# A change to a kernel

A Trainium2 kernel in raw Bass. Each change is traced through the code before it is run; then its result is given, and at the end why.

## The inputs

From the reference program:

~~~python
kernel_name = 'mk_gnn_resnorm_d4_gnn_r32_5a0b48'
~~~

The reference program's inputs, by name, type and shape:

~~~text
x: float32 [3125, 64]
src: int32 [53125]
dst: int32 [53125]
edge_attr_64: float32 [53125, 64]
edge_weight: float32 [53125]
edge_weight_n2: float32 [53125]
L0_gnn_W1: float32 [64, 256]
L0_gnn_a1_src: float32 [8, 32]
L0_gnn_a1_dst: float32 [8, 32]
L0_gnn_b1: float32 [256]
L0_gnn_W2: float32 [256, 64]
L0_gnn_a2_src: float32 [1, 64]
L0_gnn_a2_dst: float32 [1, 64]
L0_gnn_b2: float32 [64]
L1_gnn_Wn: float32 [64, 64]
L1_gnn_bn: float32 [64]
L1_gnn_We1: float32 [64, 64]
L1_gnn_be1: float32 [64]
L1_gnn_We2: float32 [64, 64]
L1_gnn_be2: float32 [64]
L1_gnn_Wc: float32 [64, 64]
L1_gnn_bc: float32 [64]
L1_gnn_Wp: float32 [64, 64]
L1_gnn_bp: float32 [64]
L2_gnn_l1_wq: float32 [64, 128]
L2_gnn_l1_bq: float32 [128]
L2_gnn_l1_wk: float32 [64, 128]
L2_gnn_l1_bk: float32 [128]
L2_gnn_l1_wv: float32 [64, 128]
L2_gnn_l1_bv: float32 [128]
L2_gnn_l1_ws: float32 [64, 64]
L2_gnn_l1_bs: float32 [64]
L2_gnn_l2_wq: float32 [64, 128]
L2_gnn_l2_bq: float32 [128]
L2_gnn_l2_wk: float32 [64, 128]
L2_gnn_l2_bk: float32 [128]
L2_gnn_l2_wv: float32 [64, 128]
L2_gnn_l2_bv: float32 [128]
L2_gnn_l2_ws: float32 [64, 64]
L2_gnn_l2_bs: float32 [64]
L3_gnn_W_low: float32 [64, 64]
L3_gnn_W_high: float32 [64, 64]
L3_gnn_W_mlp: float32 [64, 64]
L3_gnn_av_low: float32 [64, 1]
L3_gnn_av_high: float32 [64, 1]
L3_gnn_av_mlp: float32 [64, 1]
L3_gnn_att_vec: float32 [3, 3]
~~~

## The kernel

This version passes the check below. Parts that the changes do not touch are left out, as marked.

~~~python
from contextlib import ExitStack
import concourse.bass as bass
from concourse import mybir
P = 128
N, D, E = 3125, 64, 53125
KN = -(-N // P)
NPAD = KN * P
T = -(-E // P)
T += -T % 8
EPAD = T * P
G = 8
RING = 4
STEPS = T + KN - 1
S = STEPS + -STEPS % (G * RING)
# ... lines 15 to 21 stand in the diff
U = X1 + 1
PER_BANK = 512 // U
HEADS, HID = 8, 32
BIG = 1e30
LOG2 = 0.6931471805599453
EPS = 1e-5
assert T % C == 0 and S % C == 0 and SP <= P and S <= 512
F32 = mybir.dt.float32
I32 = mybir.dt.int32
ALU = mybir.AluOpType
ACT = mybir.ActivationFunctionType
AX = mybir.AxisListType.X
class Signal:
    def __init__(self, handle):
        self.sem, self.base = handle, 0
def build(nc, a, out):
    with ExitStack() as ctx:
        def sb(name, shape, dt=F32):
            return ctx.enter_context(nc.sbuf_tensor(name, shape, dt))
        def sem(name):
            return ctx.enter_context(nc.semaphore(name))
        ps = ctx.enter_context(nc.psum_tensor("ps", [P, 8, 512], F32))
# ... lines 44 to 122 left out
        def dense_programs(sources, weights, dest):
# ... lines 124 to 156 left out
            def scalar(act):
                for n, (i, nj) in enumerate(blocks):
# ... lines 159 to 165 left out
            def vector(dve):
                for n, (i, nj) in enumerate(blocks):
# ... lines 168 to 178 left out
        def on_vector(steps, scalar=()):
            with nc.Block() as block:
# ... lines 181 to 190 left out
                if scalar:
                    @block.scalar
                    def _(act):
                        for n, run in enumerate(scalar):
# ... lines 195 to 254 left out
        def load_steps(of, engine, at, n):
            return nc.values_load_multi_w_load_instructions(
                some(of, at, n), engines=(engine,), min_val=0, max_val=KN - 1 if of is step_i else 4 * 512 - U,
# ... lines 258 to 272 left out
        def aggregate(H, weight, gather=None, loops=None):
            W, F = (P, X1) if H == 1 else (D, D)
            acc = view(arena, 3584, KN, H * W)
            at = 3584 + KN * H * W
            oh, messages = view(arena, at, 2 * G, P), view(arena, at + 2 * G * P, 2 * G, H * W)
            ready, done = sem_take("messages_ready"), sem_take("batch_multiplied")
            onehot_ready = sem_take("onehots_ready")
            by_pool = gather is None
            def multiply(eng, par, b):
                to = messages[:, par * G:(par + 1) * G, :]
# ... lines 283 to 286 left out
            def await_half(eng, b):
                if not isinstance(b, int) or b >= 2:
                    eng.wait_ge(done, b - 1)
            with nc.Block() as block:
# ... lines 291 to 300 left out
                if gather is not None:
# ... lines 302 to 311 left out
                def _(pe):
                    frame_sums(True)
                    with pe.Fori(0, NG // 2) as r:
                        for par in range(2):
# ... lines 316 to 319 left out
                            for j in range(G):
                                last = add_step(blocks[j] * P,
                                                oh[:, par * G + j, :], messages[:, par * G + j, :])
                            last.then_inc(done, 1)
                    frame_sums(False).then_inc(done, 1)
                @block.vector
                def _(dve):
                    def build(par, b):
                        await_half(dve, b)
                        if loops is not None:
                            V.tensor_copy(messages[:, par * G:(par + 1) * G, X1:X1 + 1], some(loops, b * G, G))
                        V.tensor_tensor(oh[:, par * G:(par + 1) * G, :], lane[:, :].unsqueeze(1).to_broadcast([P, G, P]),
                                        some(dsel, b * G, G).unsqueeze(2).to_broadcast([P, G, P]),
                                        ALU.is_equal).then_inc(onehot_ready, 1)
                        if gather is not None:
# ... lines 335 to 337 left out
                    if H == 1:
                        Vector(dve)[V.memset(messages, 0.0)]
# ... lines 340 to 344 left out
                    dve.wait_ge(done, NG + 1)
                    take_sums(acc)
            return acc
        def attend(table, H, tab, hid, chunks, first=None, keep=False):
            dot = hid is None
            F = 2 * X1 if dot else H * hid
            W = F if dot else F + 2 * H
            width = D if dot else F + H
            RW = X1 if dot else W
            two = H < 8
            held = 40 if dot else REAL if two else 12
            xr = view(x_all, 0, held * G, RW)
            if dot:
# ... lines 358 to 360 left out
            halves = view(sums_in, sums_at, 2 if two else 1, KN * W)
            sum_of = [halves[:, k % (2 if two else 1), :].rearrange("p (k w) -> p k w", w=W) for k in range(2)]
            LATE = 2 if two else 1
            SLOTS = 3
            at = 3250 if dot else 6800
            ohT, oh = view(arena, at, SLOTS, G * P), view(arena, at + SLOTS * G * P, 2, G * P)
            if dot:
                messages, prod = view(work, 0, 2, G, W), view(x_all, sums_at + 2 * KN * W, G, W)
# ... lines 369 to 372 left out
            sc = view(score, 0, S, H) if dot else None
            at = S * H if dot else 3 * P
# ... lines 375 to 381 left out
            if dot:
# ... lines 383 to 388 left out
            STEP_BANK, BANKS = (4, 3) if dot else (2, 3)
            SOFT = 7 if dot else 5
            ENDS = 2 * P if dot else 0
            CARRY = ENDS + 240
            SPREAD = CARRY + 2 * H + 1
            def score_place(h):
                return SOFT + h // 4, (h % 4) * P
            def weight_place(h, n):
                return SOFT, (h * P if dot else h * n)
            gathered = [sem_take("gathered") for _ in range(8)]
            oh_in = [sem_take("onehots_in") for _ in range(2)]
            ohT_in = [sem_take("onehotsT_in") for _ in range(SLOTS)]
            oh_made, ohT_made, measured = sem_take("onehots_made"), sem_take("onehotsT_made"), sem_take("distances_made")
            oh_kept = [sem_take("onehots_kept") for _ in range(2)]
            ohT_kept = [sem_take("onehotsT_kept") for _ in range(SLOTS)]
            rows_in, flags_in = sem_take("chain_rows_in"), sem_take("flags_in")
            given, multiplied, scored = sem_take("dst_rows_ready"), sem_take("dst_rows_multiplied"), sem_take("scored")
            messages_ready, done, summed = sem_take("messages_ready"), sem_take("step_multiplied"), sem_take("step_summed")
            second_ready, weights_in = sem_take("second_head_ready"), sem_take("weights_taken")
            bent, scores_out, scores_in = sem_take("scores_bent"), sem_take("scores_turned"), sem_take("scores_taken")
            scanned, ends_out = sem_take("scanned"), sem_take("ends_turned")
# ... lines 410 to 443 stand in the diff
                def _(pool):
                    for g in range(REAL):
                        if g >= 8:
                            pool.wait_ge(gathered[g % 8], 16 * G * (g // 8))
                        if g >= held:
                            pool.wait_ge(done, G * (g - held + 1))
                        for j in range(G):
                            n = g * G + j
                            pool.indirect_dma_start(
                                out=xr[:, n % (held * G), 0:width], out_offset=None, in_=table,
                                in_offset=bass.IndirectOffsetOnAxis(ap=src_i[:, n:n + 1], axis=0),
                            ).then_inc(gathered[g % 8], 16)
                @block.sync
                def _(sp):
                    def load_T(g):
                        what = onehotT_dram[g] if dot else dst_dram[g * G:(g + 1) * G, :].rearrange("s e -> (s e)").partition_broadcast(P)
                        sp.dma_start(ohT[:, g % SLOTS, :], what).then_inc(ohT_in[g % SLOTS], 16)
                    def load_one(g):
                        sp.dma_start(oh[:, g % 2, :], onehot_dram[g]).then_inc(oh_in[g % 2], 16)
                    def load_flags(c):
                        lo, n = chunks[c][0] * G, (chunks[c][1] - chunks[c][0]) * G
                        for k, at in enumerate((flag_f, flag_b)):
                            sp.dma_start(at[0:n], flags_dram[k, lo:lo + n, :].unsqueeze(1).to_broadcast([n, H, P])).then_inc(flags_in, 16)
                        for k, at in enumerate((in_first, in_last)):
                            sp.dma_start(at[0:n], flags_dram[k + 2, lo:lo + n, :]).then_inc(flags_in, 16)
                    for g in range(SLOTS):
                        load_T(g)
                    sp.dma_start(rows.rearrange("p n s -> p (n s)"), rows_dram[0:H, :]).then_inc(rows_in, 16)
                    load_flags(0)
                    if dot:
                        for g in range(2):
                            load_one(g)
                    for what, n in order():
                        if what == "scores":
                            if keep:
                                sp.wait_ge(ohT_made, n + 1)
                                sp.dma_start(onehotT_dram[n], ohT[:, n % SLOTS, :]).then_inc(ohT_kept[n % SLOTS], 16)
                            was = n - 1
                            if was >= 0 and was + SLOTS < REAL:
                                sp.wait_ge(given, was + 1)
                                if keep:
# ... lines 485 to 495 stand in the diff
                    if keep:
                        for k in range(SLOTS):
                            sp.wait_ge(ohT_kept[k], 16 * len(range(k, REAL, SLOTS)))
                        for k in range(2):
                            sp.wait_ge(oh_kept[k], 16 * len(range(k, REAL, 2)))
                @block.tensor
                def _(pe):
                    def scores(g):
                        blocks = load_steps(step_i, mybir.EngineType.PE, g * G, G)
                        if dot:
                            pe.wait_ge(ohT_in[g % SLOTS], 16 * (g // SLOTS + 1))
                            if g:
                                pe.wait_ge(multiplied, g)
                        else:
                            pe.wait_ge(ohT_made, g + 1)
                            if g >= 2:
                                pe.wait_ge(scored, g - 1)
                        for j in range(G):
                            at = (ps[:, j // 2, (j % 2) * 256:(j % 2) * 256 + F] if dot else ps[:, g % 2, j * H:(j + 1) * H])
                            last = nc.tensor.matmul(at, ohT[:, g % SLOTS, j * P:(j + 1) * P],
                                                    tab[:, bass.ds(blocks[j], 1), :].rearrange("p a f -> p (a f)"),
                                                    start=True, stop=True)
                        last.then_inc(given, 1)
                    def softmax(c, k):
                        lo, hi = chunks[c][0] * G, chunks[c][1] * G
                        n = hi - lo
                        if k == 0:
                            pe.wait_ge(bent, c + 1)
                            for h in range(H):
                                b, at = score_place(h)
                                here = lo % (held * G)
                                from_ = sc[:, lo:hi, h] if dot else xr[:, here:here + n, F + h]
                                last = nc.tensor.transpose(ps[0:n, b, at:at + P], from_, ident[:, :])
                            last.then_inc(scores_out, 1)
                        if k == 1:
                            pe.wait_ge(scanned, c + 1)
                            for m, at in enumerate((P - 1, 0)):
                                last = nc.tensor.transpose(ps[0:H, 7, ENDS + m * 120:ENDS + m * 120 + n], bwd[0:n, :, at], ident[0:n, 0:n])
                            last.then_inc(ends_out, 1)
                        if k == 2:
                            pe.wait_ge(chained, c + 1)
                            if not dot:
                                nc.tensor.transpose(ps[0:n, 7, CARRY + 2 * H:CARRY + 2 * H + 1], rows[0:1, 1, lo + 1:hi + 1], ident[0:1, 0:1])
                            for m, row in enumerate((run, back)):
                                last = nc.tensor.transpose(ps[0:n, 7, CARRY + m * H:CARRY + (m + 1) * H], row[:, 0:n], ident[0:H, 0:H])
                            last.then_inc(carries_out, 1)
                        if k == 3:
                            pe.wait_ge(exped, c + 1)
                            for h in range(H):
                                b, at = weight_place(h, n)
                                last = nc.tensor.transpose(ps[:, b, at:at + n], scT[0:n, h, :], ident[0:n, 0:n])
                            if not dot:
                                pe.wait_ge(top_ready, c + 1)
                                for h in range(H):
                                    last = nc.tensor.transpose(ps[:, SOFT + 1, h * n:(h + 1) * n], fwd[0:n, h, :], ident[0:n, 0:n])
                            last.then_inc(weights_out, 1)
                    def sums(s):
                        if dot:
                            pe.wait_ge(oh_in[s % 2], 16 * (s // 2 + 1))
                            pe.wait_ge(second_ready, s + 1)
                        else:
                            pe.wait_ge(oh_made, s + 1)
                        if s in starts and s:
                            pe.wait_ge(weights_in, starts.index(s) + 1)
                            nc.tensor.matmul(ps[:, 7, SPREAD:SPREAD + H + 1], oh[0:1, s % 2, 0:P], factor,
                                             start=True, stop=True).then_inc(factor_out, 1)
                        if two:
                            pe.wait_ge(messages_ready, s + 1)
                        for j in range(G):
                            n = s * G + j
                            if not two:
                                pe.wait_ge(messages_ready, n + 1)
                            if n >= BANKS:
                                pe.wait_ge(summed, n + 2 - BANKS)
                            row = messages[:, s % 2, j, :] if dot else xr[:, n % (held * G), :]
                            nc.tensor.matmul(ps[:, STEP_BANK + n % BANKS, 0:W], oh[:, s % 2, j * P:(j + 1) * P], row,
                                             start=True, stop=True).then_inc(done, 1)
                    if first is not None:
                        first[0](pe)
                        pe.wait_ge(taken.sem, taken.base)
                    for what, n in order():
                        if what == "scores":
                            scores(n)
# ... lines 579 to 585 stand in the diff
                        act.wait_ge(ohT_in[g % SLOTS], 16 * (g // SLOTS + 1))
                        nc.scalar.activation(ohT[:, g % SLOTS, :], ohT[:, g % SLOTS, :], ACT.Abs, bias=minus_lane[:, :]).then_inc(measured, 1)
                        act.wait_ge(measured, count_measured())
                        nc.scalar.activation(ohT[:, g % SLOTS, :], ohT[:, g % SLOTS, :], ACT.Relu, bias=1.0, scale=-1.0).then_inc(ohT_made, 1)
                    made = [0]
                    def count_measured():
                        made[0] += 1
                        return made[0]
                    def second_head(s):
                        c = [k for k, (lo, hi) in enumerate(chunks) if lo <= s < hi][0]
                        act.wait_ge(weights_in, c + 1)
                        if s >= 2:
                            act.wait_ge(done, (s - 1) * G)
                        for j in range(G):
                            n = s * G + j
                            last = nc.scalar.activation(messages[:, s % 2, j, X1:2 * X1], xr[:, n % (held * G), :], ACT.Copy,
                                                        scale=sc[:, n, 1:2])
                        last.then_inc(second_ready, 1)
                    def softmax(c, k):
                        n = (chunks[c][1] - chunks[c][0]) * G
                        if k == 0:
                            act.wait_ge(scores_out, c + 1)
                            for b in range(-(-H // 4)):
                                w = min(4, H - 4 * b)
                                last = nc.scalar.copy(scT[0:n, 4 * b:4 * b + w, :].rearrange("p h e -> p (h e)"), ps[0:n, SOFT + b, 0:w * P])
                            last.then_inc(scores_in, 1)
                        if k == 3:
                            act.wait_ge(centred, c + 1)
                            if c:
                                nc.scalar.activation(factor[:, 0:H], factor[:, 0:H], ACT.Exp)
                            nc.scalar.activation(scT[0:n], scT[0:n], ACT.Exp).then_inc(exped, 1)
                    if first is not None:
                        first[1](act)
                    for what, n in order():
                        if what == "scores" and not dot:
# ... lines 621 to 626 stand in the diff
                def _(dve):
                    v = Vector(dve)
                    def here(g):
                        return xr[:, g % held * G:(g % held + 1) * G, :]
                    def scores(g):
                        dve.wait_ge(given, g + 1)
                        dve.wait_ge(gathered[g % 8], 16 * G * (g // 8 + 1))
                        if not dot:
                            at = here(g)[:, :, F:F + H]
                            V.tensor_tensor(at, at, ps[:, g % 2, 0:G * H].rearrange("p (j h) -> p j h", h=H), ALU.add).then_inc(scored, 1)
                            return
                        if g:
                            dve.wait_ge(scored, g)
                        for j in range(2):
                            last = V.tensor_tensor(
                                prod.rearrange("p (b j) (h x) -> p b j h x", j=2, h=H)[:, :, j],
                                ps[:, 0:4, j * 256:j * 256 + F].rearrange("p b (h x) -> p b h x", h=H),
# ... lines 644 to 649 stand in the diff
                    def softmax(c, k):
                        lo, hi = chunks[c][0] * G, chunks[c][1] * G
                        n = hi - lo
                        start = lo % (held * G)
                        def flat(x, n):
                            return x[0:n].rearrange("p h e -> p (h e)")
                        def all_heads(flag):
                            return flag.unsqueeze(1).to_broadcast([n, H, P])
                        if k == 0:
                            dve.wait_ge(scored, chunks[c][1])
                            if dot:
                                dve.nop().then_inc(bent, 1)
                            else:
                                part = xr[:, start:start + n, F:F + H]
                                V.scalar_tensor_tensor(out=part, in0=part, scalar=0.2, in1=part, op0=ALU.mult, op1=ALU.max).then_inc(bent, 1)
                        if k == 1:
                            dve.wait_ge(flags_in, 64 * (c + 1))
                            dve.wait_ge(scores_in, c + 1)
                            v[V.tensor_tensor_scan(flat(fwd, n), flat(flag_f, n), flat(scT, n), -BIG, ALU.add, ALU.max)]
                            V.tensor_tensor_scan(flat(bwd, n)[:, ::-1], flat(flag_b, n)[:, ::-1], flat(fwd, n)[:, ::-1],
                                                 -BIG, ALU.add, ALU.max).then_inc(scanned, 1)
                        if k == 2:
                            dve.wait_ge(ends_out, c + 1)
                            v[V.tensor_copy(head[:, 0:n], ps[0:H, 7, ENDS + 120:ENDS + 120 + n])]
                            v[V.tensor_copy(tail[:, lo:hi], ps[0:H, 7, ENDS:ENDS + n])]
                            if c == 0:
                                dve.wait_ge(rows_in, 16)
                            v[V.tensor_tensor_scan(tail[:, lo:hi], rows[:, 0, lo:hi], tail[:, lo:hi],
                                                   tail[:, lo - 1:lo] if c else -BIG, ALU.add, ALU.max)]
                            V.memset(back[:, n - 1:n], -BIG)
                            v[V.tensor_tensor_scan(head[:, 0:n][:, ::-1], rows[:, 2, lo:hi][:, ::-1], head[:, 0:n][:, ::-1],
                                                   -BIG, ALU.add, ALU.max)]
                            if c:
                                V.tensor_tensor(run[:, 0:n], tail[:, lo - 1:hi - 1], rows[:, 1, lo:hi], ALU.add)
# ... lines 684 to 686 left out
                            V.tensor_tensor(back[:, 0:n - 1], head[:, 1:n], rows[:, 1, lo + 1:hi], ALU.add).then_inc(chained, 1)
                        if k == 3:
                            dve.wait_ge(carries_out, c + 1)
                            v[V.tensor_copy(carry[0:n], ps[0:n, 7, CARRY:CARRY + 2 * H].rearrange("p (k h) -> p k h", k=2))]
                            if not dot:
                                v[V.tensor_scalar(is_last[0:n], flag_b[0:n, 0, :], 0.0, None, ALU.is_lt)]
                                v[V.tensor_scalar(is_last[0:n, P - 1:P], ps[0:n, 7, CARRY + 2 * H:CARRY + 2 * H + 1], -0.5 * BIG, None, ALU.is_lt)]
                            for m, mask in enumerate((in_first, in_last)):
                                if H == 8:
                                    v[V.tensor_tensor(wide[0:n], all_heads(mask[0:n]), carry[0:n, m, :].unsqueeze(2).to_broadcast([n, H, P]), ALU.add)]
                                    v[V.tensor_tensor(bwd[0:n], bwd[0:n], wide[0:n], ALU.max)]
                                    continue
# ... lines 699 to 704 left out
                            V.tensor_tensor(scT[0:n], scT[0:n], bwd[0:n], ALU.subtract).then_inc(centred, 1)
                            if not dot:
                                V.tensor_tensor(fwd[0:n], bwd[0:n], all_heads(is_last[0:n]), ALU.mult).then_inc(top_ready, 1)
                            dve.nop().then_inc(flags_used, 1)
                        if k == 4:
                            dve.wait_ge(weights_out, c + 1)
                            if dot:
                                v[V.tensor_copy(sc[:, lo:hi, :].rearrange("p s h -> p h s"),
# ... lines 713 to 718 left out
                            dve.nop().then_inc(weights_in, 1)
                    def onehots(s):
                        if s >= 2:
                            dve.wait_ge(done, (s - 1) * G)
                            if keep:
                                dve.wait_ge(oh_kept[s % 2], 16 * (s // 2))
                        V.tensor_tensor(oh[:, s % 2, :].rearrange("p (j e) -> p j e", j=G), lane[:, :].unsqueeze(1).to_broadcast([P, G, P]),
                                        dsel[:, s * G:(s + 1) * G].unsqueeze(2).to_broadcast([P, G, P]),
                                        ALU.is_equal).then_inc(oh_made, 1)
                    def messages_of(s):
                        if not dot:
                            onehots(s)
                        if dot:
                            if s >= 2:
                                dve.wait_ge(done, (s - 1) * G)
                            V.tensor_tensor(messages[:, s % 2, :, 0:X1], here(s), sc[:, s * G:(s + 1) * G, 0:1].to_broadcast([P, G, X1]),
                                            ALU.mult).then_inc(messages_ready, 1)
                        elif two:
                            at = here(s)[:, :, 0:F]
                            V.tensor_tensor(at, at, here(s)[:, :, F:F + 1].to_broadcast([P, G, F]), ALU.mult).then_inc(messages_ready, 1)
                    def scale_step(n):
# ... lines 740 to 746 stand in the diff
                                scale_step(s * G + j)
                        if s in starts and s:
                            dve.wait_ge(factor_out, starts.index(s))
                            dve.wait_ge(summed, s * G + 1)
                            v[V.tensor_scalar(kept, ps[:, 7, SPREAD + H:SPREAD + H + 1], -1.0, 1.0, ALU.mult, ALU.add)]
                            v[V.tensor_tensor(spread, ps[:, 7, SPREAD:SPREAD + H], kept.to_broadcast([P, H]), ALU.add)]
                            n = 2 if two else 1
                            block_of = halves.rearrange("p t (k w) -> p t k w", w=W)[:, :, bass.ds(blocks[0], 1), :]
                            if dot:
                                at = block_of.rearrange("p t a (h x) -> p t (a h) x", h=H)
                                v[V.tensor_tensor(at, at, spread.unsqueeze(1).unsqueeze(3).to_broadcast([P, n, H, X1]), ALU.mult)]
                            else:
                                at = block_of[:, :, :, 0:F].rearrange("p t a (h x) -> p t (a h) x", h=H)
                                v[V.tensor_tensor(at, at, spread.unsqueeze(1).unsqueeze(3).to_broadcast([P, n, H, hid]), ALU.mult)]
                                at = block_of[:, :, :, F:F + H].rearrange("p t a h -> p t (a h)")
                                v[V.tensor_tensor(at, at, spread.unsqueeze(1).to_broadcast([P, n, H]), ALU.mult)]
                        for j in range(G):
                            n = s * G + j
                            if not two and j + 2 < G:
                                scale_step(n + 2)
                            dve.wait_ge(done, n + 1)
# ... lines 768 to 773 stand in the diff
                    V.memset(halves, 0.0).then_inc(summed, 1)
                    if dot:
                        v[V.memset(xr[:, :, D:X1], 1.0)]
# ... lines 777 to 788 stand in the diff
            return sum_of[0]
        def add_self_loop(H, acc, own, row, dest, work_at):
            F = row.shape[2]
            none, tot = view(work_at, 0, KN, H), view(work_at, KN * H, KN, H)
            pair = view(work_at, 2 * KN * H, 2, KN, H)
            sums, den, top = acc[:, :, 0:F], acc[:, :, F:F + H], acc[:, :, F + H:F + 2 * H]
            sums4, row4, dest4 = (x.rearrange("p k (h c) -> p k h c", h=H) for x in (sums, row, dest))
            def steps(v, ask):
                v[V.tensor_scalar(none, den, 0.0, None, ALU.is_gt)]
                v[V.tensor_tensor(top, top, none, ALU.mult)]
                v[V.tensor_scalar(none, none, -1.0, BIG, ALU.add, ALU.mult)]
                v[V.tensor_tensor(top, top, none, ALU.add)]
                v[V.tensor_tensor(tot, top, own, ALU.max)]
                v[V.tensor_tensor(pair[:, 0], top, tot, ALU.subtract)]
                v[V.tensor_tensor(pair[:, 1], own, tot, ALU.subtract)]
                ask()
                v[V.tensor_tensor(tot, den, pair[:, 0], ALU.mult)]
                v[V.tensor_tensor(tot, tot, pair[:, 1], ALU.add)]
                v[V.tensor_scalar(tot, tot, 1e-16, None, ALU.add)]
                v[V.reciprocal(tot, tot)]
                v[V.tensor_tensor(pair, pair, tot.unsqueeze(1).to_broadcast([P, 2, KN, H]), ALU.mult)]
# ... lines 810 to 814 left out
        def order_edges(raw_i, next_i, raw_f, rows, ea_sorted, raw_sorted):
            NB = -(-NPAD // 512)
            oh, node_no, start, work = (view(x_all, n * NPAD, NPAD) for n in range(4))
# ... lines 818 to 855 left out
            with nc.Block() as block:
# ... lines 857 to 864 left out
                def _(pe):
                    def by_bank(start, stop):
                        for n in range(NB):
                            w = min(512, NPAD - n * 512)
                            last = nc.tensor.matmul(ps[:, n, 0:w], ones, oh[:, n * 512:n * 512 + w], start=start, stop=stop)
# ... lines 870 to 898 left out
                def _(dve):
                    v = Vector(dve)
                    def onehots(t):
                        return V.tensor_tensor(oh, node_no, some(raw_f[:, 0, :], t, 1).to_broadcast([P, NPAD]), ALU.is_equal)
                    link = sem_take("tile_chain")
                    LINKS = 12
                    with if_unsorted(dve):
# ... lines 906 to 913 left out
                        V.memset(oh, 1.0).then_inc(link, 1)
# ... lines 915 to 918 left out
                        V.tensor_tensor_scan(start, oh, work, 0.0, ALU.mult, ALU.add).then_inc(link, 1)
# ... lines 920 to 923 left out
                        with dve.Fori(0, T) as t:
# ... lines 925 to 930 left out
                            then(3, V.tensor_tensor(work, oh, start, ALU.mult))
# ... lines 932 to 1012 left out
        dst_dram = nc.dram_tensor("dst_in_block", (S, P), F32).ap()
# ... lines 1014 to 1033 left out
        ends = view(x_all, 11100, 2, HEADS)
        dstT_steps = view(x_all, 17500, C, P)[0:SP]
        place, bank = view(x_all, 16500, S)[0:1], view(x_all, 17000, S)[0:1]
        with nc.Block() as block:
            @block.vector
            def _(dve):
                v = Vector(dve)
                v[V.memset(ones, 1.0)]
                v[V.tensor_copy(ends[:, 0, :], ident[:, 0:1].to_broadcast([P, HEADS]))]
                v[V.tensor_copy(ends[:, 1, :], ident[:, P - 1:P].to_broadcast([P, HEADS]))]
# ... lines 1044 to 1096 left out
            def _(pe):
# ... lines 1098 to 1116 left out
                for n in range(2):
                    last = nc.tensor.matmul(ps[0:HEADS, 6 + n, 0:S], ends[:, n, :], key, start=True, stop=True)
# ... lines 1119 to 1162 left out
        def table(name, width):
            return nc.dram_tensor(name, (NPAD, width), F32).ap()
# ... lines 1165 to 1169 left out
        F = HEADS * HID
# ... lines 1171 to 1194 left out
        onehot_dram = nc.dram_tensor("onehots", (REAL, P, G * P), F32).ap()
        onehotT_dram = nc.dram_tensor("onehots_turned", (REAL, P, G * P), F32).ap()
# ... lines 1197 to 1238 left out
        acc = attend(table1, 1, tab1, D, CHUNKS, keep=True)
# ... lines 1240 to 1269 left out
        onehot_ready, done = sem_take("onehots_ready"), sem_take("group_multiplied")
# ... lines 1271 to 1283 left out
        with nc.Block() as block:
# ... lines 1285 to 1307 left out
            def inside(g, lo=0, hi=NG):
                return not isinstance(g, int) or lo <= g < hi
# ... lines 1310 to 1318 left out
            def _(pe):
                def body(g, r, slot):
# ... lines 1321 to 1332 left out
                    if inside(g - 1):
# ... lines 1334 to 1339 left out
                        last.then_inc(done, 1)
# ... lines 1341 to 1344 left out
                frame_sums(False, narrow=True).then_inc(done, 1)
# ... lines 1346 to 1367 left out
            def _(dve):
# ... lines 1369 to 1374 left out
                def body(g, r, slot):
# ... lines 1376 to 1392 left out
                    if inside(g):
                        if not isinstance(g, int) or g >= 2:
                            dve.wait_ge(done, g - 1)
# ... lines 1396 to 1401 left out
                dve.wait_ge(done, NG + 1)
# ... lines 1403 to 1430 left out
        for n, (tab_dram, cur) in enumerate(((table3, xs[:, :, :]), (table4, state))):
# ... lines 1432 to 1451 left out
            acc = attend(tab_dram, 2, tab, None, CHUNKS, dense_programs([cur], [kq], tab))
            recycle()
            agg = view(x_all, 0, KN, 2 * X1)
            def steps(v, ask):
                sums = acc.rearrange("p k (h x) -> p k h x", h=2)
                inv = small[:, 0:2 * KN].rearrange("p (k h) -> p k h", h=2)
                v[V.tensor_scalar(inv, sums[:, :, :, D], 1e-16, None, ALU.add)]
                v[V.reciprocal(inv, inv)]
                v[V.tensor_tensor(agg.rearrange("p k (h x) -> p k h x", h=2), sums,
# ... lines 1461 to 1480 left out
        load([(Wlh[0:D, 0:D], a["L3_gnn_W_low"]), (Wlh[D:P, D:2 * D], a["L3_gnn_W_high"]),
              (Wm[:, 2 * D:3 * D], a["L3_gnn_W_mlp"]), (ew, ew_dram),
              (att, a["L3_gnn_att_vec"].partition_broadcast(P))]
             + [(av[:, n, :], a[f"L3_gnn_av_{m}"].partition_broadcast(P)) for n, m in enumerate(("low", "high", "mlp"))])
# ... lines 1485 to 1526 left out
def kernel(**inputs):
    import numpy as np
    import concourse.bacc as bacc
    from concourse.bass_utils import run_bass_kernel_spmd
# ... lines 1531 to 1568 left out
~~~

## The check

Each version is built for the chip and then run in the instruction-level simulator with its race detector on. The run must end, and the outputs must be finite and agree with the reference within bounds. A version can fail by a data race, a semaphore race, a deadlock, NaN or inf, wrong values, a read of memory that it has not written, or a refusal by the build. The simulator fills memory that was never written with NaN and refuses most reads of bytes that still belong to an earlier tile.

## Change 1, to the kernel above

~~~diff
--- before.py
+++ after.py
@@ -15,7 +15,7 @@
 NG = S // G
 REAL = -(-STEPS // G)
 HEAD_CHUNKS = [(lo, min(lo + 6, REAL)) for lo in range(0, REAL, 6)]
-CHUNKS = [(0, 15), (15, 30), (30, 43), (43, 51), (51, REAL)]
+CHUNKS = [(0, 16), (16, 30), (30, 41), (41, 48), (48, 52), (52, REAL)]
 C = 4
 TP, SP = T // C, S // C
 X1 = D + 1
@@ -410,34 +410,64 @@
             chained, carries_out = sem_take("chained"), sem_take("carries_turned")
             centred, exped, weights_out = sem_take("centred"), sem_take("exp_done"), sem_take("weights_turned")
             flags_used, factor_out, top_ready = sem_take("flags_used"), sem_take("factor_spread"), sem_take("last_edges_ready")
-            def order():
-                queue, parts = [], []
-                ends = [hi for _, hi in chunks]
+            ends = [hi for _, hi in chunks]
+            def heads_by_chunk():
+                queue = []
                 for g in range(REAL):
-                    to_come = [e for e in ends if e > g][0] - g
-                    n = -(-len(queue) // (to_come + (0 if not two else 4)))
+                    n = -(-len(queue) // ([e for e in ends if e > g][0] - g))
                     now, queue = queue[0:n], queue[n:]
-                    if now:
-                        yield "messages", now[0]
                     yield "scores", g
-                    for k, s in enumerate(now):
-                        if k:
-                            yield "messages", s
-                        yield "sums", s
+                    for s in now:
+                        yield "messages", s
+                        yield "sums", (s, None)
                     if g + 1 in ends:
-                        parts += [(ends.index(g + 1), k) for k in range(5)]
-                    for _ in range(len(parts) if not two or g + 1 == REAL else 1):
-                        if parts:
-                            c, k = parts.pop(0)
+                        c = ends.index(g + 1)
+                        yield "bend", c
+                        for k in range(4):
                             yield "softmax", (c, k)
-                            if k == 4:
-                                queue += list(range(*chunks[c]))
-                            if g + 1 == REAL and queue and k < 4:
-                                yield "messages", queue[0]
-                                yield "sums", queue.pop(0)
+                        queue = list(range(*chunks[c]))
                 for s in queue:
                     yield "messages", s
-                    yield "sums", s
+                    yield "sums", (s, None)
+            def interleaved():
+                queue, parts, made = [], [], [-1]
+                def next_part():
+                    if parts:
+                        c, k = parts.pop(0)
+                        yield "softmax", (c, k)
+                        if k == 3:
+                            queue.extend(range(*chunks[c]))
+                def next_sum():
+                    s = queue.pop(0)
+                    if s > made[0]:
+                        yield "messages", s
+                    made[0] = queue[0] if queue else s
+                    yield "sums", (s, queue[0] if queue else None)
+                for g in range(REAL):
+                    yield "scores", g
+                    if g + 1 == REAL:
+                        yield "reduce", g
+                        yield "bend", len(ends) - 1
+                        yield from next_sum()
+                        parts += [(len(ends) - 1, k) for k in range(4)]
+                        while parts:
+                            yield from next_part()
+                            if queue:
+                                yield from next_sum()
+                        continue
+                    yield from next_part()
+                    to_come = [e for e in ends if e > g][0] - g
+                    for _ in range(-(-len(queue) // (to_come + 2))):
+                        yield from next_sum()
+                    yield "reduce", g
+                    yield from next_part()
+                    if g + 1 in ends:
+                        yield "bend", ends.index(g + 1)
+                        parts += [(ends.index(g + 1), k) for k in range(4)]
+                while queue:
+                    yield from next_sum()
+            def order():
+                return interleaved() if two else heads_by_chunk()
             starts = [lo for lo, _ in chunks]
             with nc.Block() as block:
                 @block.gpsimd
@@ -485,11 +515,12 @@
                                     sp.wait_ge(ohT_kept[was % SLOTS], 16 * (was // SLOTS + 1))
                                 load_T(was + SLOTS)
                         if what == "sums" and keep:
-                            sp.wait_ge(oh_made, n + 1)
-                            sp.dma_start(onehot_dram[n], oh[:, n % 2, :]).then_inc(oh_kept[n % 2], 16)
-                        if what == "sums" and dot and n + 2 < REAL:
-                            sp.wait_ge(done, (n + 1) * G)
-                            load_one(n + 2)
+                            s = n[0]
+                            sp.wait_ge(oh_made, s + 1)
+                            sp.dma_start(onehot_dram[s], oh[:, s % 2, :]).then_inc(oh_kept[s % 2], 16)
+                        if what == "sums" and dot and n[0] + 2 < REAL:
+                            sp.wait_ge(done, (n[0] + 1) * G)
+                            load_one(n[0] + 2)
                         if what == "softmax" and n[1] == 3 and n[0] + 1 < len(chunks):
                             sp.wait_ge(flags_used, n[0] + 1)
                             load_flags(n[0] + 1)
@@ -579,7 +610,7 @@
                         if what == "softmax":
                             softmax(*n)
                         if what == "sums":
-                            sums(n)
+                            sums(n[0])
                 @block.scalar
                 def _(act):
                     def turned_onehots(g):
@@ -621,6 +652,8 @@
                             turned_onehots(n)
                         if what == "messages" and dot:
                             second_head(n)
+                        if what == "sums" and dot and n[1] is not None:
+                            second_head(n[1])
                         if what == "softmax":
                             softmax(*n)
                 @block.vector
@@ -644,6 +677,7 @@
                                 here(g).rearrange("p (b j) x -> p b j x", j=2)[:, :, j].unsqueeze(2)
                                 .to_broadcast([P, G // 2, H, X1]), ALU.mult)
                         last.then_inc(multiplied, 1)
+                    def reduce(g):
                         dve.wait_ge(multiplied, g + 1)
                         V.tensor_reduce(sc[:, g * G:(g + 1) * G, :].rearrange("p g h -> p (g h)"),
                                         prod.rearrange("p g (h x) -> p (g h) x", h=H), AX, ALU.add).then_inc(scored, 1)
@@ -740,7 +774,7 @@
                         row = xr[:, n % (held * G), :]
                         at = row[:, 0:F].rearrange("p (h c) -> p h c", h=H)
                         V.tensor_tensor(at, at, row[:, F:F + H].unsqueeze(2).to_broadcast([P, H, hid]), ALU.mult).then_inc(messages_ready, 1)
-                    def sums(s):
+                    def sums(s, ahead):
                         blocks = load_steps(step_i, mybir.EngineType.DVE, s * G, G)
                         if not two:
                             for j in range(2):
@@ -768,6 +802,8 @@
                             dve.wait_ge(summed, max(n + 2 - LATE, 1))
                             at = sum_of[n % 2][:, bass.ds(blocks[j], 1), :].rearrange("p a w -> p (a w)")
                             V.tensor_tensor(at, at, ps[:, STEP_BANK + n % BANKS, 0:W], ALU.add).then_inc(summed, 1)
+                            if j == 3 and ahead is not None:
+                                messages_of(ahead)
                     if first is not None:
                         first[2](dve)
                     V.memset(factor, 1.0)
@@ -777,12 +813,16 @@
                     for what, n in order():
                         if what == "scores":
                             scores(n)
+                        if what == "reduce" and dot:
+                            reduce(n)
+                        if what == "bend":
+                            softmax(n, 0)
                         if what == "softmax":
-                            softmax(*n)
+                            softmax(n[0], n[1] + 1)
                         if what == "messages":
                             messages_of(n)
                         if what == "sums":
-                            sums(n)
+                            sums(*n)
                     if two:
                         dve.wait_ge(summed, REAL * G + 1)
                         V.tensor_tensor(sum_of[0], sum_of[0], sum_of[1], ALU.add)
~~~

### Trace

**Step 1. Hunks in order.**
- `CHUNKS` becomes (0,16),(16,30),(30,41),(41,48),(48,52),(52,REAL). This alters n in `softmax` and `starts`.
- `order()` is split into `heads_by_chunk` and `interleaved`. There are new events "bend" and "reduce", `sums` carries (s, ahead), and softmax parts are k 0..3.
- SP: `n[0]` is used for `oh_made`, `oh_kept`, `done` and `load_one`.
- PE: `sums(n[0])`.
- ACT: `second_head(n[1])` runs at a "sums" event.
- DVE `scores` is cut: `reduce(g)` holds the `tensor_reduce` into `sc` that increments `scored`.
- DVE `sums(s, ahead)` calls `messages_of(ahead)` after j == 3.
- DVE dispatch: bend runs `softmax(n, 0)`, and softmax runs `k + 1`.

**Step 2. Constants.** T = 416, STEPS = 440, S = 448, REAL = 55, G = 8. The steps per chunk, n, are 128, 112, 88, 56, 32, 24. Before, the largest was 15*8 = 120. CHUNKS feeds the H = 1 attend (`CHUNKS, keep=True`) and both H = 2 attends. HEAD_CHUNKS is untouched at n ≤ 48.

**Step 3. Do the softmax events still meet their semaphores?** For chunk c, DVE bend increments `bent`. Event (c,0): PE waits `bent`, transposes, and increments `scores_out`; ACT copies and increments `scores_in`; DVE part 1 scans and increments `scanned`. Event (c,1): PE waits `scanned` and increments `ends_out`; DVE part 2 increments `chained`. Event (c,2): PE waits `chained`; DVE part 3 increments `centred` and `flags_used`. Event (c,3): ACT waits `centred` and increments `exped`; PE turns the weights; DVE part 4 increments `weights_in`. SP's `load_flags` at k == 3 waits `flags_used`, raised one event earlier. Each producer precedes its waiter in the shared order, so no cycle shows.

**Step 4. Does `reduce` keep `scored` and `prod` right?** `scores(g)` multiplies and increments `multiplied`. `reduce(g)` waits `multiplied` g+1 and increments `scored`. The next `scores` has `dve.wait_ge(scored, g)` before it rewrites `prod`. Bend follows "reduce" at both of its places, and part 0 waits `scored` at chunks[c][1]. For non-dot the add itself increments `scored`, and "reduce" is skipped by `and dot`. Closed.

**Step 5. Are messages made once, and not over live slots?** The first sum is s = 0 with made = -1: "messages" 0, then made = 1 and sums (0,1). Next, s = 1 is not > 1, so no duplicate. At s = 15 the queue empties and made = 15, so 16 > 15 yields messages again. `messages_of(s+1)` waits `done` ≥ s*G, meaning sums through s-1, which DVE has already consumed. In the keep case it also waits `oh_kept`, which SP raises from the earlier sums s-1. ACT's `second_head(s+1)` waits the same `done`. `weights_in` holds because the queue grows only after k == 3.

**Step 6. Run the interleaving by hand.** Bend 0 is at g = 15. At g = 16 parts 0 and 1 run, at g = 17 parts 2 and 3, and the queue is 0..15. At g = 18, ceil(16/14) = 2 sums. At g = 29 two are left. Chunk 1 joins the queue at g = 31, chunk 2 at g = 42, chunk 3 (41..47) at g = 49. At g = 50 and 51 two sums each run, leaving 3. At g = 52 and 53 one each, then chunk 4 joins: [47,48,49,50,51]. At g = 54: bend 5, sums 47 (ahead 48), softmax (5,0), sums 48, softmax (5,1), and so on. `sums(48)` uses chunk 4's `factor` before part 2 of chunk 5 runs on DVE. The ring of 40 groups for dot needs sum 14 done by g = 54, which happened by g = 31.

**Step 7. Bank 7 around that start.** For dot, SOFT = 7. After softmax (5,0) PE enters `sums(48)`, with 48 in `starts`. Its waits before the SPREAD matmul are `oh_in`, `second_ready` 49 and `weights_in` 5. ACT met `second_ready` 49 at the sums-47 event, before its own `nc.scalar.copy(scT..., ps[0:n, SOFT + b, ...])` for chunk 5. No listed wait holds PE until `scores_in`. So PE may write columns 501..503 of bank 7 while ACT reads columns 0..255. The Trainium skill's PSUM page says two engines on one bank and quadrant collide even at disjoint columns. The bytes are disjoint, so a byte-wise detector sees nothing; a bank-wise one may. This stands as a possible fault.

**Step 8. Does n = 128 fit the bank layout?** The PE lines are `ps[0:H, 7, ENDS + m * 120:ENDS + m * 120 + n]` for m over (P-1, 0). With H = 2, ENDS = 256: m = 0 writes 256..383 and m = 1 writes 376..503. With H = 1, ENDS = 0: 0..127 and 120..247. Columns 120..127 of the first are overwritten by the second. By the PSUM page, PSUM writes land in issue order and a transpose overwrites, so m = 1 wins. It is one engine in order, not a race.

**Step 9. Who reads the damaged columns?** `V.tensor_copy(tail[:, lo:hi], ps[0:H, 7, ENDS:ENDS + n])` reads all 128. So `tail` for steps 120..127 holds `bwd[0:8, :, 0]`, the first-edge maxima of steps 0..7, in place of the last-edge maxima. `head` is read from ENDS+120 and is right. CARRY (ENDS+240) is inside the columns that m = 1 writes, but it is rewritten in part 2 after `chained`, and SPREAD is first used at s = 16. Those two do no harm.

**Step 10. Does the error cancel?** `run` is `tail[:, lo - 1:hi - 1]` plus `rows` in the chunks with c > 0; chunk 0's own form lies in lines left out. `tail[:, 127]` feeds chunk 1 at its first step and the scan's initial value. In part 3 the carry joins `bwd` by max and is subtracted from the scores. For a destination crossing such a step boundary inside chunk 0, edges of the earlier step take the right maximum through `back`, while later edges take a foreign one where it is larger than their own. Softmax cancels a shift only if all edges of a destination share it. `factor` too starts from a wrong tail. Because `bwd` keeps each step's own maximum, the exponent stays at or below zero, so the result is finite.

**Step 11. Are the SBUF operands wide enough for 128?** Partition slices [0:n] with n = 128 are legal. The views of `head`, `run` and `back` lie in lines left out; if one were 120 wide the build could refuse. That is not shown and carries no verdict.

**Step 12. Weighing.** The overlap of steps 8 and 9 is certain on every schedule and happens in all three CHUNKS attends. The bank-7 overlap of step 7 depends on timing and on a bank-wise detector. The damage touches only a few destinations per attend, so a loose bound could hide it, but weights off by exp of a score gap spread through the later layers. The forecast is finite outputs that disagree with the reference.

Verdict before the run: it gives wrong values (chance of passing: 8 in 100).

### Result

The version failed with a data race.

~~~text
PsumBankConflict: PSUM bank conflict (core 0): Activation READ(ps) and the earlier PE WRITE(ps) both use PSUM bank 7, partitions 0-31, and nothing orders them: the earlier instruction is PE instruction #4391 and engine Activation is only synchronized with PE instructions through #4390.
Prior Instruction I-39950 :  PE Matmult wait:S[weights_taken_2]>=5 out=[dt.float32@ps_set+4085:[[4096, 128], [1, 3]]] in=[dt.float32@small_set+6:[[150, 1], [1, 3]], dt.float32@arena_set+6322:[[12800, 1], [1, 128]]] start_tensor_calc=True stop_tensor_calc=True tile_size=(32, 128) tile_position=(0, 0)  update:S[factor_spread_2]++1
Current Instruction I-40627 : ACT TensorCopy wait:S[scores_turned_2]>=6 out=[dt.float32@work_set+2080:[[3072, 24], [1, 256]]] in=[dt.float32@ps_set+3584:[[4096, 24], [1, 256]]]  update:S[scores_taken_2]++1
~~~

## Trying a fix

Step 7 found it: `ps_set+4085` is bank 7, column 501, the SPREAD product of `sums(48)`. The ACT copy reads from 3584, column 0, after `scores_turned_2` 6, which covers PE only through #4390, not #4391. PE must await `scores_in` first; steps 8 and 9 name the second slip, the stride of 120.

~~~diff
--- before.py
+++ after.py
@@ -389,6 +389,6 @@
             STEP_BANK, BANKS = (4, 3) if dot else (2, 3)
             SOFT = 7 if dot else 5
-            ENDS = 2 * P if dot else 0
-            CARRY = ENDS + 240
+            ENDS = 0
+            CARRY = 2 * P
             SPREAD = CARRY + 2 * H + 1
             def score_place(h):
@@ -532,4 +532,5 @@
                 @block.tensor
                 def _(pe):
+                    turned = [0]
                     def scores(g):
                         blocks = load_steps(step_i, mybir.EngineType.PE, g * G, G)
@@ -553,4 +554,5 @@
                         if k == 0:
                             pe.wait_ge(bent, c + 1)
+                            turned[0] = c + 1
                             for h in range(H):
                                 b, at = score_place(h)
@@ -562,5 +564,5 @@
                             pe.wait_ge(scanned, c + 1)
                             for m, at in enumerate((P - 1, 0)):
-                                last = nc.tensor.transpose(ps[0:H, 7, ENDS + m * 120:ENDS + m * 120 + n], bwd[0:n, :, at], ident[0:n, 0:n])
+                                last = nc.tensor.transpose(ps[0:H, 7, ENDS + m * P:ENDS + m * P + n], bwd[0:n, :, at], ident[0:n, 0:n])
                             last.then_inc(ends_out, 1)
                         if k == 2:
@@ -589,4 +591,5 @@
                         if s in starts and s:
                             pe.wait_ge(weights_in, starts.index(s) + 1)
+                            pe.wait_ge(scores_in, turned[0])
                             nc.tensor.matmul(ps[:, 7, SPREAD:SPREAD + H + 1], oh[0:1, s % 2, 0:P], factor,
                                              start=True, stop=True).then_inc(factor_out, 1)
@@ -705,5 +708,5 @@
                         if k == 2:
                             dve.wait_ge(ends_out, c + 1)
-                            v[V.tensor_copy(head[:, 0:n], ps[0:H, 7, ENDS + 120:ENDS + 120 + n])]
+                            v[V.tensor_copy(head[:, 0:n], ps[0:H, 7, ENDS + P:ENDS + P + n])]
                             v[V.tensor_copy(tail[:, lo:hi], ps[0:H, 7, ENDS:ENDS + n])]
                             if c == 0:
~~~

Before `sums(48)` PE now waits for `scores_in` 6; ACT's copy needs nothing from that sum, so no cycle arises. The two end rows take columns 0 to 255 once the scores are read, and the weights overwrite them only after `exped`. CARRY starts at 256 and SPREAD ends at column 263 for two heads, 281 for eight. The remaining risk is a left-out line that assumes 120 steps or the old columns, or a later bank conflict. Chance of passing: 77 in 100.

The patched version passed the check.

The run confirms that the added wait removes the conflict and that the new columns build and agree; no chip ran it. The patch cures the fault and keeps the interleaving, giving up the overlap of the start-48 product with ACT's copy. In the H = 1 attend the wait is more than needed, since scores lie in bank 5 and SPREAD in bank 7.

## Why change 1 failed

The deciding rule is bank × quadrant, not address. The message applies it, and the Trainium skill's PSUM page reports that a chip returns status 1004 and mostly wrong reads when the two accesses overlap in time, even at disjoint columns.

Before the change, start 43 was the only one to fall among a later chunk's softmax parts. It came after `softmax (4, 1)`, whose `scanned` wait implies `scores_in`.

The trace in hindsight. Step 7 found the exact pair, bank and missing wait, but closed with "This stands as a possible fault", and step 12 said it "depends on timing and on a bank-wise detector". The check's list names a data race without saying that its detector works by bank; the message shows that it does, and a missing order stands on every schedule. It should have ranked first.

Steps 8 to 12 put wrong values above it. The overlap in `ENDS + m * 120` at n = 128 is real in the code, but step 10 never sized the error against the bounds, so step 12's forecast of disagreeing outputs was too strong. The failing run stopped at the conflict, and the patched version removed both slips at once, so neither run shows what the overlap alone would do.

To carry over. When a reordered schedule puts a PE write to a PSUM bank between the transpose that fills it and another engine's read of it, check for a wait that shows, directly or through another engine, that the read has ended, or for one that holds the read until the write has ended. Check by bank and quadrant and not by columns. Count a missing order as a certain failure under a detector that works by bank.
